# A change to a kernel

A Trainium2 kernel in Tile for eight cores. Each change is traced through the code before it is run; then its result is given, and at the end why.

## The inputs

From the reference program:

~~~python
kernel_name = 'mk_adaln_d1_jaxref_r8_cfa9b4'
~~~

The reference program's inputs, by name, type and shape, before any split over the cores:

~~~text
L0_attn_x: bfloat16 [16, 256, 128]
L0_attn_w_qkv: bfloat16 [128, 3072]
L0_attn_w_o: bfloat16 [1024, 128]
L0_attn_log_p: bfloat16 [16, 1, 1]
L0_attn_log_a: bfloat16 [16, 1, 1]
L0_attn_w1: bfloat16 [32, 32]
L0_attn_b1: bfloat16 [32]
L0_attn_w2: bfloat16 [32, 16]
L0_attn_b2: bfloat16 [16]
L0_ffn_gate_w: bfloat16 [8, 128]
L0_ffn_lb_bias: bfloat16 [8]
L0_ffn_expert_gate_w: bfloat16 [8, 64, 128]
L0_ffn_expert_up_w: bfloat16 [8, 64, 128]
L0_ffn_expert_down_w: bfloat16 [8, 128, 64]
L0_ffn_shared_gate_w: bfloat16 [128, 128]
L0_ffn_shared_up_w: bfloat16 [128, 128]
L0_ffn_shared_down_w: bfloat16 [128, 128]
L0_c: bfloat16 [16, 128]
L0_wmod: bfloat16 [128, 768]
~~~

## The kernel

This version passes the check below.

~~~python
import ml_dtypes
import numpy as np
import concourse.bass as bass
from concourse import mybir
F32 = mybir.dt.float32
BF = mybir.dt.bfloat16
HF = mybir.dt.float16
A = mybir.ActivationFunctionType
OP = mybir.AluOpType
AX = mybir.AxisListType
PSUM = bass.MemoryType.PSUM
BIG = 1e30
def input_shard_spec():
    m = ("core_a", "core_b", "hbm")
    return {"L0_attn_x": (m, None, None), "L0_c": (m, None)}
def _tables():
    d = np.arange(64)
    inv = 1.0 / 10000.0 ** (np.arange(0, 64, 2, dtype=np.float32) / 64.0)
    ang = np.arange(256, dtype=np.float32)[None, :] * inv[d % 32][:, None].astype(np.float32)
    cos, sin = np.cos(ang), np.sin(ang)
    sin = np.where((d < 32)[:, None], -sin, sin)
    cos, sin = np.tile(cos, (2, 1)), np.tile(sin, (2, 1))
    p = np.arange(128)
    m = np.arange(256)
    dist8 = np.abs(p[:, None] % 8 + 248 - m[None, :])
    future = np.where(m[None, :] - 248 > p[:, None] % 8, -BIG, 0.0)
    dist4 = np.abs(p[:, None] % 4 + 252 - np.arange(260)[None, :])
    cf = np.concatenate([dist8, future, dist4], 1).astype(np.float32)
    ident = np.eye(128)
    e8 = (p[:, None] == p[None, :] // 8) * 1.0
    e4 = (p[:, None] == np.arange(64)[None, :] // 4) * 1.0
    f4 = (p[:, None] == p[None, :] // 4) * 1.0
    mask8 = (p[:, None] % 8 == np.arange(8)[None, :]) * 1.0
    mask2 = np.concatenate([(p[:, None] % 4 + 4 * h == np.arange(8)[None, :]) * 1.0 for h in range(2)], 1)
    mask4 = (p[:, None] % 4 == np.arange(4)[None, :]) * 1.0
    cb = np.concatenate([ident, cos * 0.125, cos, sin * 0.125, sin, e8, e4, f4, mask8, mask2, mask4], 1)
    ex1 = (np.arange(8)[:, None] == np.arange(512)[None, :] // 64) * 1.0
    exn = np.where(np.arange(8)[:, None] == np.arange(512)[None, :] // 64, -BIG, 0.0)
    return cf, cb.astype(np.float16), np.concatenate([exn, ex1], 1).astype(ml_dtypes.bfloat16)
def kernel(tc, ins, outs):
    nc = tc.nc
    x, c = ins["L0_attn_x"], ins["L0_c"]
    cf_np, cb_np, exn_np = _tables()
    cf_d = nc.inline_tensor(cf_np, name="tab_f")
    cb_d = nc.inline_tensor(cb_np, name="tab_b")
    exn_d = nc.inline_tensor(exn_np, name="tab_x")
    out = outs[0]
    with (
        tc.tile_pool(name="one", bufs=1) as one,
        tc.tile_pool(name="two", bufs=2) as two,
        tc.tile_pool(name="pS", bufs=3, space=PSUM) as pS,
        tc.tile_pool(name="pH", bufs=3, space=PSUM) as pH,
        tc.tile_pool(name="pM", bufs=2, space=PSUM) as pM,
        tc.manual_schedule(engines={mybir.EngineType.Activation}),
    ):
        def misc(dt=F32, n=512):
            return pM.tile([128, n], dt, name="misc", tag="misc")
        def hbank():
            return pH.tile([128, 512], F32, name="hb", tag="hb")
        def sbank():
            return pS.tile([128, 512], F32, name="S", tag="S")
        nc.scalar.preload_act_table_set("natural_log_exp_and_others")
        xs = one.tile([128, 2, 2, 128], BF, name="xs")
        wqkv = one.tile([128, 3072], BF, name="wqkv")
        cT = one.tile([128, 2], BF, name="cT")
        wmod = one.tile([128, 768], BF, name="wmod")
        cbt = one.tile([128, cb_np.shape[1]], HF, name="cbt")
        cft = one.tile([128, cf_np.shape[1]], F32, name="cft")
        prm = one.tile([16, 3], BF, name="prm")
        w1a = one.tile([16, 32], BF, name="w1a")
        w1b = one.tile([16, 32], BF, name="w1b")
        w2 = one.tile([32, 16], BF, name="w2")
        b1t = one.tile([128, 32], BF, name="b1t")
        nc.sync.dma_start(out=xs[:].rearrange("p b k h -> p (b k) h"), in_=x[:, :, :].flatten_outer_dims().rearrange("(n p) h -> p n h", p=128))
        nc.scalar.dma_start(out=cT[:], in_=c[:, :].rearrange("b h -> h b"))
        nc.sync.dma_start(out=cbt[:], in_=cb_d[:, :])
        nc.scalar.dma_start(out=wqkv[:, 1024:2048], in_=ins["L0_attn_w_qkv"][:, 1024:2048])
        nc.sync.dma_start(out=wmod[:], in_=ins["L0_wmod"][:, :])
        nc.scalar.dma_start(out=wqkv[:, 0:1024], in_=ins["L0_attn_w_qkv"][:, 0:1024])
        nc.sync.dma_start(out=prm[:, 0:1], in_=ins["L0_attn_log_p"][:, 0, :])
        nc.sync.dma_start(out=prm[:, 1:2], in_=ins["L0_attn_log_a"][:, 0, :])
        nc.sync.dma_start(out=prm[:, 2:3], in_=ins["L0_attn_b2"][:].unsqueeze(1))
        nc.sync.dma_start(out=w1a[:], in_=ins["L0_attn_w1"][0:16, :])
        nc.sync.dma_start(out=w1b[:], in_=ins["L0_attn_w1"][16:32, :])
        nc.sync.dma_start(out=w2[:], in_=ins["L0_attn_w2"][:, :])
        nc.sync.dma_start(out=cft[:], in_=cf_d[:, :])
        nc.sync.dma_start(out=b1t[64:65, :], in_=ins["L0_attn_b1"][:].unsqueeze(0))
        nc.sync.dma_start(out=wqkv[:, 2048:3072], in_=ins["L0_attn_w_qkv"][:, 2048:3072])
        wo = one.tile([128, 8, 128], BF, name="wo")
        nc.sync.dma_start(out=wo[:], in_=ins["L0_attn_w_o"][:, :].rearrange("(k p) h -> p k h", p=128))
        wg = one.tile([128, 5, 128], BF, name="wg")
        wu = one.tile([128, 5, 128], BF, name="wu")
        wd = one.tile([128, 8, 64], BF, name="wd")
        wds = one.tile([128, 128], BF, name="wds")
        nc.sync.dma_start(out=wg[:, 0:4, :], in_=ins["L0_ffn_expert_gate_w"][:, :, :].rearrange("(k e) i h -> (e i) k h", e=2))
        nc.sync.dma_start(out=wg[:, 4, :], in_=ins["L0_ffn_shared_gate_w"][:, :])
        nc.sync.dma_start(out=wu[:, 0:4, :], in_=ins["L0_ffn_expert_up_w"][:, :, :].rearrange("(k e) i h -> (e i) k h", e=2))
        nc.sync.dma_start(out=wu[:, 4, :], in_=ins["L0_ffn_shared_up_w"][:, :])
        nc.sync.dma_start(out=wd[:], in_=ins["L0_ffn_expert_down_w"][:, :, :].rearrange("e h i -> h e i"))
        nc.sync.dma_start(out=wds[:], in_=ins["L0_ffn_shared_down_w"][:, :])
        exn = one.tile([8, 1024], BF, name="exn")
        nc.sync.dma_start(out=exn[:], in_=exn_d[:, :])
        gw = one.tile([8, 128], BF, name="gw")
        nc.sync.dma_start(out=gw[:], in_=ins["L0_ffn_gate_w"][:, :])
        lb = one.tile([1, 8], BF, name="lb")
        nc.sync.dma_start(out=lb[:], in_=ins["L0_ffn_lb_bias"][:].unsqueeze(0))
        o = 0
        def cut(n):
            nonlocal o
            r = cbt[:, o:o + n]
            o += n
            return r
        ident, cosqh, coskh, sinq, sink = cut(128), cut(256), cut(256), cut(256), cut(256)
        e8, e4, f4, mask8, mask2, mask4 = cut(128), cut(64), cut(128), cut(8), cut(16), cut(4)
        dist8, future, dist4 = cft[:, 0:256], cft[:, 256:512], cft[:, 512:772]
        QZ = one.tile([128, 2, 32, 4, 48], HF, name="QZ")
        Kr = one.tile([128, 8, 2, 256], HF, name="Kr")
        Va = one.tile([128, 2, 2, 16, 65], HF, name="Va")
        NP = 3
        Pt = [one.tile([128, 2, 256], HF, name=f"Pt{i}") for i in range(NP)]
        identb = one.tile([128, 128], BF, name="identb")
        nc.vector.tensor_copy(identb[:], ident)
        eps = one.tile([128, 1], F32, name="eps")
        nc.vector.memset(eps[:], -0.5)
        def layernorm(src, dst, n, act=False):
            st = two.tile([128, n, 6], F32, name="st")
            mv = two.tile([128, n, 2], F32, name="mv")
            for i in range(n):
                nc.vector.bn_stats(st[:, i, :], src[:, i, :])
            for i in range(n):
                nc.vector.bn_aggr(mv[:, i, :], st[:, i, :])
            ve = two.tile([128, n], F32, name="ve")
            nc.vector.tensor_scalar(ve[:], mv[:, :, 1], 1e-5, None, OP.add)
            rs = two.tile([128, n], F32, name="rs")
            if act:
                nc.scalar.activation(rs[:], ve[:], A.Ln)
                nc.scalar.activation(rs[:], rs[:], A.Exp, scale=-0.5)
            else:
                nc.gpsimd.tensor_tensor(rs[:], ve[:], eps[:, 0:1].broadcast_to([128, n]), OP.pow)
            for i in range(n):
                nc.vector.tensor_scalar(dst[:, i, :], src[:, i, :], mv[:, i, 0:1], rs[:, i:i + 1], OP.subtract, OP.mult)
        ec = one.tile([128, 2], F32, name="ec")
        nc.scalar.activation(ec[:], cT[:], A.Exp, scale=-1.0)
        nc.vector.tensor_scalar(ec[:], ec[:], 1.0, None, OP.add)
        nc.vector.reciprocal(ec[:], ec[:])
        sc = one.tile([128, 2], HF, name="sc")
        nc.vector.tensor_tensor(sc[:], ec[:], cT[:], OP.mult)
        xh = one.tile([128, 4, 128], HF, name="xh")
        layernorm(xs.rearrange("p b k h -> p (b k) h"), xh, 4, True)
        for k in range(2):
            for q in range(4):
                nc.gpsimd.memset(QZ[:, k, 8 * q:8 * q + 8].bitcast(F32), 0.0)
        nc.gpsimd.memset(Va[:, :, :, :, 64:65], 1.0)
        for t in Pt:
            nc.gpsimd.memset(t[:].bitcast(F32), 0.0)
        pm = misc()
        for i, ch in enumerate((0, 1, 3, 4)):
            nc.tensor.matmul(pm[:, 2 * i:2 * i + 2], wmod[:, ch * 128:ch * 128 + 128], sc[:], start=True, stop=True)
        modT = one.tile([128, 4, 2], F32, name="modT")
        pmv = pm[:, 0:8].rearrange("p (i b) -> p i b", b=2)
        nc.vector.tensor_copy(modT[:], pmv)
        nc.vector.tensor_scalar(modT[:, 1, :], pmv[:, 1, :], 1.0, None, OP.add)
        nc.vector.tensor_scalar(modT[:, 3, :], pmv[:, 3, :], 1.0, None, OP.add)
        wsw = one.tile([128, 2048], BF, name="wsw")
        wv = wqkv[:, 0:2048].rearrange("p (c s d) -> p c s d", s=2, d=32)
        sv = wsw.rearrange("p (c s d) -> p c s d", s=2, d=32)
        for c0 in (16, 0):
            nc.vector.tensor_copy(sv[:, c0:c0 + 16, 0, :], wv[:, c0:c0 + 16, 1, :])
            nc.vector.tensor_copy(sv[:, c0:c0 + 16, 1, :], wv[:, c0:c0 + 16, 0, :])
        hT = one.tile([128, 2, 2, 128], HF, name="hT")
        px = misc(HF, 1024)
        for i in range(4):
            nc.tensor.transpose(px[:, i * 128:i * 128 + 128], xh[:, i, :], ident)
        pxv = px[:, 0:512].rearrange("p (b k t) -> p b k t", k=2, b=2)
        for b in range(2):
            nc.vector.tensor_scalar(hT[:, :, b, :], pxv[:, b, :, :], modT[:, 1, b:b + 1], modT[:, 0, b:b + 1], OP.mult, OP.add)
        KF = one.tile([128, 256], F32, name="KF")
        KT4 = one.tile([128, 260], HF, name="KT4")
        W1S = one.tile([128, 2, 32, 4], HF, name="W1S")
        W2S = one.tile([128, 2, 16, 8], HF, name="W2S")
        W1K = one.tile([128, 32, 4], HF, name="W1K")
        HK = one.tile([128, 260], F32, name="HK")
        def tables():
            pw = misc()
            nc.tensor.matmul(pw[:, 0:32], e8[0:16, :], w1a[:], start=True, stop=True)
            nc.tensor.matmul(pw[0:64, 32:64], e4[0:16, :], w1b[:], start=True, stop=True, skip_group_check=True)
            nc.tensor.matmul(pw[:, 64:80], f4[0:32, :], w2[:], start=True, stop=True, skip_group_check=True)
            for hf in range(2):
                nc.vector.tensor_tensor(
                    W1S[:, hf], pw[:, 0:32].unsqueeze(2).broadcast_to([128, 32, 4]),
                    mask8[:, 4 * hf:4 * hf + 4].unsqueeze(1).broadcast_to([128, 32, 4]), OP.mult)
                nc.vector.tensor_tensor(
                    W2S[:, hf], pw[:, 64:80].unsqueeze(2).broadcast_to([128, 16, 8]),
                    mask2[:, 8 * hf:8 * hf + 8].unsqueeze(1).broadcast_to([128, 16, 8]), OP.mult)
            nc.vector.tensor_tensor(
                W1K[0:64], pw[0:64, 32:64].unsqueeze(2).broadcast_to([64, 32, 4]),
                mask4[0:64].unsqueeze(1).broadcast_to([64, 32, 4]), OP.mult)
            pe = misc()
            nc.tensor.matmul(pe[:, 0:3], e8[0:16, :], prm[:], start=True, stop=True)
            nc.tensor.matmul(pe[0:64, 3:6], e4[0:16, :], prm[:], start=True, stop=True, skip_group_check=True)
            pp = one.tile([128, 6], F32, name="pp")
            nc.vector.memset(pp[:], 0.0)
            nc.vector.tensor_copy(pp[:, 0:3], pe[:, 0:3])
            nc.vector.tensor_copy(pp[0:64, 3:6], pe[0:64, 3:6])
            sp = one.tile([128, 6], F32, name="sp")
            nc.vector.scalar_tensor_tensor(sp[:], pp[:], -1.0, pp[:], OP.mult, OP.max)
            yield
            nc.gpsimd.tensor_tensor(future, future, pp[:, 2:3].broadcast_to([128, 256]), OP.add)
            nc.scalar.activation(sp[:], sp[:], A.Exp, scale=-1.0)
            nc.scalar.activation(sp[:], sp[:], A.Ln, bias=1.0)
            nc.vector.scalar_tensor_tensor(sp[:], pp[:], 0.0, sp[:], OP.max, OP.add)
            npc = one.tile([128, 6], F32, name="npc")
            nc.vector.tensor_scalar(npc[:], sp[:], -1.0, None, OP.mult)
            yield
            nc.scalar.activation(KF[:], dist8, A.Ln, scale=sp[:, 1:2], bias=1.0)
            nc.vector.scalar_tensor_tensor(KF[:], KF[:], npc[:, 0:1], future, OP.mult, OP.add)
            l4 = one.tile([128, 260], F32, name="l4")
            nc.scalar.activation(l4[0:64, :], dist4[0:64, :], A.Ln, scale=sp[0:64, 4:5], bias=1.0)
            nc.vector.memset(KT4[64:96, :], 1.0)
            nc.vector.tensor_scalar(KT4[0:64, :], l4[0:64, :], npc[0:64, 3:4], None, OP.mult)
            yield
            nc.scalar.activation(W1K[64:65], b1t[64:65].unsqueeze(2).broadcast_to([1, 32, 4]), A.Copy)
            yield
            ph = misc()
            nc.tensor.matmul(ph[:, 0:260], W1K[0:65].rearrange("p c r -> p (c r)"), KT4[0:65, :], start=True, stop=True)
            nc.scalar.activation(HK[:], ph[:, 0:260], A.Copy)
            yield
        def warm(rhs, bank=hbank):
            nc.tensor.matmul(bank()[:, 0:rhs.shape[-1]], ident, rhs, start=True, stop=True)
        def rope(blk, pair, isk, bank, pool2, heat=False):
            csh = (coskh if isk else cosqh)[:, blk * 128:blk * 128 + 128]
            sn = (sink if isk else sinq)[:, blk * 128:blk * 128 + 128]
            r = two.tile([128, 2, 2, 2, 128], HF, name="r", bufs=4)
            t1 = two.tile([128, 2, 2, 128], HF, name="t1", bufs=4)
            t2 = two.tile([128, 2, 2, 128], HF, name="t2", bufs=4)
            for s in range(2):
                pq = bank()
                cc = (8 if isk else 0) + 2 * pair + s
                rhs = hT[:, blk].rearrange("p b t -> p (b t)")
                nc.tensor.matmul(pq[:, 0:256], wqkv[:, cc * 128:cc * 128 + 128], rhs, start=True, stop=True)
                nc.tensor.matmul(pq[:, 256:512], wsw[:, cc * 128:cc * 128 + 128], rhs, start=True, stop=True)
                nc.scalar.activation(r[:, s].rearrange("p q b t -> p (q b t)"), pq[:], A.Copy)
                yield
            nc.vector.tensor_tensor(t1[:], r[:, :, 0], csh.unsqueeze(1).unsqueeze(1).broadcast_to([128, 2, 2, 128]), OP.mult)
            e2 = nc.gpsimd if pool2 else nc.vector
            e2.tensor_tensor(t2[:], r[:, :, 1], sn.unsqueeze(1).unsqueeze(1).broadcast_to([128, 2, 2, 128]), OP.mult)
            if heat:
                for t in (t1, t2):
                    warm(t.rearrange("p s b t -> p (s b t)"), bank)
            if isk:
                nc.gpsimd.tensor_tensor(Kr[:, 2 * pair:2 * pair + 2, :, blk * 128:blk * 128 + 128], t1[:], t2[:], OP.add)
            else:
                for hh in range(2):
                    pr = slice(64 * hh, 64 * hh + 64)
                    dst = QZ[pr, blk, :, pair, :].rearrange("p n (s c) -> p s n c", s=3)[:, 0:3:2, :, 8 * hh:8 * hh + 8]
                    nc.vector.tensor_tensor(dst, t1[pr].rearrange("p s b (g i) -> p s (b g) i", i=8),
                                            t2[pr].rearrange("p s b (g i) -> p s (b g) i", i=8), OP.add)
            yield
        def vproj(blk, eng):
            for b in range(2):
                for s in range(2):
                    pv = misc()
                    nc.tensor.matmul(pv[:], hT[:, blk, b, :], wqkv[:, 2048 + 512 * s:2560 + 512 * s], start=True, stop=True)
                    dst, src = Va[:, blk, b, 8 * s:8 * s + 8, 0:64], pv.rearrange("p (h d) -> p h d", d=64)
                    if eng == "act":
                        nc.scalar.activation(dst, src, A.Copy)
                    else:
                        nc.vector.tensor_copy(dst, src)
                    yield
        Ts, Sb, Xb, Gb = {}, {}, {}, {}
        def unit_a(g, act):
            n = 8 * (g + 1)
            S = sbank()
            for b in range(2):
                for t in range(4):
                    for k in range(2):
                        lhsT = QZ[:, g // 16, 16 * b + g % 16, t, 16 * k:16 * k + 32]
                        nc.tensor.matmul(
                            S[32 * t:32 * t + 32, b * n:b * n + n], lhsT, Kr[:, 2 * t + k, b, 0:n],
                            start=(b == 0 and k == 0), stop=False, tile_position=(0, 32 * t), skip_group_check=True)
            X = two.tile([128, 512], HF, name="X", bufs=3)
            if act:
                nc.scalar.activation(X[:, 0:2 * n], S[:, 0:2 * n], A.Copy)
            else:
                nc.vector.tensor_copy(X[:, 0:2 * n], S[:, 0:2 * n])
            Sb[g], Xb[g] = S, X
        def unit_b(g, dve):
            n = 8 * (g + 1)
            X = Xb.pop(g)
            G = two.tile([128, 2, 512], HF, name="G", bufs=3)
            for hf in range(2):
                H = hbank()
                m0 = (252 if hf == 0 else 248) - 8 * g
                add = dve and hf == 1
                if not add:
                    nc.tensor.matmul(H[:, 0:2 * n], W1K[0:65].rearrange("p c r -> p (c r)"),
                                     KT4[0:65, m0:m0 + n].unsqueeze(1).broadcast_to([65, 2, n]), start=True, stop=False)
                nc.tensor.matmul(H[:, 0:2 * n], W1S[:, hf].rearrange("p c r -> p (c r)"), X[:, 0:2 * n], start=add, stop=True)
                if add:
                    HB = two.tile([128, 512], F32, name="HB")
                    nc.vector.tensor_tensor(HB[:, 0:2 * n].rearrange("p (b n) -> p b n", b=2), H[:, 0:2 * n].rearrange("p (b n) -> p b n", b=2),
                                            HK[:, m0:m0 + n].unsqueeze(1).broadcast_to([128, 2, n]), OP.add)
                    nc.scalar.activation(G[:, hf, 0:2 * n], HB[:, 0:2 * n], A.Gelu)
                else:
                    nc.scalar.activation(G[:, hf, 0:2 * n], H[:, 0:2 * n], A.Gelu)
            Gb[g] = G
        def unit_c(g):
            n = 8 * (g + 1)
            S, G = Sb.pop(g), Gb.pop(g)
            for hf in range(2):
                nc.tensor.matmul(S[:, 0:2 * n], W2S[:, hf].rearrange("p h r -> p (h r)"), G[:, hf, 0:2 * n],
                                 start=False, stop=hf == 1, skip_group_check=True)
            T = one.tile([128, 2, 8 * (g % 16 + 17)], F32, name=f"T{g % 16}", tag=f"T{g % 16}")[:, :, 0:n]
            mx = one.tile([128, 2], F32, name=f"mx{g}")
            for b in range(2):
                nc.vector.tensor_tensor_reduce(
                    T[:, b, :], S[:, b * n:b * n + n], KF[:, 248 - 8 * g:248 - 8 * g + n], -1.0, 3e38, OP.add, OP.min, mx[:, b:b + 1])
            (nc.vector if g < 16 else nc.gpsimd).tensor_tensor(T, T, mx.unsqueeze(2).broadcast_to([128, 2, n]), OP.subtract)
            Ts[g] = T
        PT = [one.tile([128, 2, k + 1, 16, 128], HF, name=f"PT{k}") for k in range(2)]
        def unit_exp(g, bs=(0, 1)):
            n = 8 * (g + 1)
            P = Pt[g % NP]
            b0, b1 = bs[0], bs[-1] + 1
            nc.scalar.activation(P[:, b0:b1, 0:n], Ts[g][:, b0:b1, :], A.Exp, scale=-1.0)
            k = g // 16
            pb = hbank()
            pt = pb.bitcast(HF)[:, 0:512].rearrange("p (b j t) -> p b j t", b=2, j=2)
            for b in bs:
                for jb in range(k + 1):
                    nc.tensor.transpose(pt[:, b, jb, :], P[:, b, jb * 128:jb * 128 + 128], ident)
            ii = 8 * (g % 16)
            for b in bs:
                nc.vector.tensor_copy(
                    PT[k][:, b, :, :, ii:ii + 8], pt[:, b, 0:k + 1, :].rearrange("p j (h i) -> p j h i", i=8))
        woG = one.tile([128, 2, 8, 128], HF, name="woG")
        dwG = one.tile([128, 2, 5, 128], HF, name="dwG")
        wgT = one.tile([128, 5, 128], BF, name="wgT")
        wuT = one.tile([128, 5, 128], BF, name="wuT")
        gwT = one.tile([128, 8], BF, name="gwT")
        def prep():
            pg = misc()
            for b in range(2):
                for i, ch in enumerate((2, 5)):
                    nc.tensor.matmul(pg[:, b * 256 + i * 128:b * 256 + i * 128 + 128], sc[:, b:b + 1].broadcast_to([128, 128]),
                                     wmod[:, ch * 128:ch * 128 + 128], start=True, stop=True)
            mg = two.tile([128, 512], F32, name="HB")
            sg = two.tile([128, 512], F32, name="HB")
            gab = one.tile([128, 2, 2, 128], HF, name="gab")
            nc.scalar.activation(mg[:], pg[:], A.Abs)
            nc.vector.tensor_scalar(mg[:], mg[:], 0.25, None, OP.max)
            nc.vector.tensor_scalar(sg[:], pg[:], 0.0, 2.0, OP.is_ge, OP.mult)
            nc.vector.scalar_tensor_tensor(gab.rearrange("p b i h -> p (b i h)"), sg[:], -1.0, mg[:], OP.add, OP.mult)
            yield
            for b in range(2):
                nc.gpsimd.tensor_tensor(woG[:, b], wo[:], gab[:, b, 0].unsqueeze(1).broadcast_to([128, 8, 128]), OP.mult)
            for src, dst in ((wg, wgT), (wu, wuT)):
                pw_ = misc(BF, 1024)
                for i in range(5):
                    nc.tensor.transpose(pw_[:, i * 128:i * 128 + 128], src[:, i, :], identb[:])
                nc.scalar.activation(dst.rearrange("p k h -> p (k h)"), pw_[:, 0:640], A.Copy)
            yield
            pd = misc(BF, 1024)
            for i in range(4):
                nc.tensor.transpose(pd[:, i * 128:i * 128 + 128], wd[:, 2 * i:2 * i + 2, :].rearrange("p e i -> p (e i)"), identb[:])
            nc.tensor.transpose(pd[:, 512:640], wds[:], identb[:])
            for b in range(2):
                nc.vector.scalar_tensor_tensor(
                    dwG[:, b], pd[:, 0:640].rearrange("p (k h) -> p k h", k=5), 0.5,
                    gab[:, b, 1].unsqueeze(1).broadcast_to([128, 5, 128]), OP.mult, OP.mult)
            yield
            pgw = misc(BF, 1024)
            nc.tensor.transpose(pgw[:, 0:8], gw[:], identb[0:8, 0:8])
            nc.vector.tensor_copy(gwT[:], pgw[:, 0:8])
            yield
        x1 = one.tile([128, 2, 2, 128], F32, name="x1")
        hid = one.tile([128, 2, 5, 2, 128], HF, name="hid")
        stat = one.tile([128, 2, 2, 16], HF, name="stat")
        ones = one.tile([128, 128], HF, name="ones")
        onesb = one.tile([1, 128], BF, name="onesb")
        nc.vector.memset(onesb[:], 1.0)
        x1h = one.tile([128, 2, 2, 128], HF, name="x1h")
        nc.vector.memset(ones[:], 1.0)
        def attn_out(k, bank, ev, bs=(0, 1)):
            for b in bs:
                On = two.tile([128, 16, 64], HF, name="On")
                for h0, h1 in ((0, 6), (6, 11), (11, 16)):
                    nh = h1 - h0
                    po = bank()
                    pov = po[:, 0:nh * 65].rearrange("p (h d) -> p h d", d=65)
                    for h in range(h0, h1):
                        for jb in range(k + 1):
                            nc.tensor.matmul(pov[:, h - h0, :], PT[k][:, b, jb, h, :], Va[:, jb, b, h, :], start=jb == 0, stop=jb == k)
                    ri = two.tile([128, 6], F32, name="ri")
                    nc.vector.reciprocal(ri[:, 0:nh], pov[:, :, 64])
                    nc.vector.tensor_tensor(On[:, h0:h1, :], pov[:, :, 0:64], ri[:, 0:nh].unsqueeze(2).broadcast_to([128, nh, 64]), OP.mult)
                    yield
                pot = bank().bitcast(HF)
                for i in range(8):
                    nc.tensor.transpose(pot[:, i * 128:i * 128 + 128], On[:, 2 * i:2 * i + 2, :].rearrange("p h d -> p (h d)"), ident)
                OT = two.tile([128, 8, 128], HF, name="OT")
                if ev == "act":
                    nc.scalar.activation(OT.rearrange("p k t -> p (k t)"), pot[:], A.Copy)
                elif ev == "dve":
                    nc.vector.tensor_copy(OT.rearrange("p k t -> p (k t)"), pot[:])
                else:
                    nc.vector.tensor_copy(OT[:, 0:4].rearrange("p k t -> p (k t)"), pot[:, 0:512])
                    nc.scalar.activation(OT[:, 4:8].rearrange("p k t -> p (k t)"), pot[:, 512:1024], A.Copy)
                yield
                pa = bank()
                for i in range(8):
                    nc.tensor.matmul(pa[:, 0:128], OT[:, i, :], woG[:, b, i, :], start=i == 0, stop=i == 7)
                nc.vector.tensor_tensor(x1[:, k, b, :], pa[:, 0:128], xs[:, b, k, :], OP.add)
                nc.gpsimd.tensor_copy(x1h[:, k, b, :], x1[:, k, b, :])
                yield
        def ffn(k, bank):
            xh2 = two.tile([128, 2, 128], HF, name="xh2")
            layernorm(x1[:, k], xh2, 2)
            yield
            h2 = two.tile([128, 2, 128], HF, name="h2")
            pl = bank()
            for b in range(2):
                nc.tensor.matmul(pl[:, 8 * b:8 * b + 8], onesb[:], lb[:], start=b == 0, stop=False, skip_group_check=True)
            ph = bank().bitcast(HF)
            for b in range(2):
                nc.tensor.transpose(ph[:, b * 128:b * 128 + 128], xh2[:, b, :], ident)
                nc.vector.tensor_scalar(h2[:, b, :], ph[:, b * 128:b * 128 + 128], modT[:, 3, b:b + 1], modT[:, 2, b:b + 1], OP.mult, OP.add)
                nc.tensor.matmul(pl[:, 8 * b:8 * b + 8], h2[:, b, :], gwT[:], start=False, stop=b == 1, skip_group_check=True)
            yield
            sg = two.tile([128, 2, 8], F32, name="sg")
            nc.scalar.activation(sg[:], pl[:, 0:16].rearrange("p (b e) -> p b e", b=2), A.Tanh, scale=0.5)
            nc.vector.tensor_scalar(sg[:], sg[:], 1.0, 0.5, OP.add, OP.mult)
            m8 = two.tile([128, 2, 8], F32, name="m8")
            rp = two.tile([128, 2, 8], F32, name="rp")
            for b in range(2):
                nc.vector.max(m8[:, b, :], sg[:, b, :])
            dn = two.tile([128, 2], F32, name="dn")
            nc.vector.scalar_tensor_tensor(dn[:], m8[:, :, 0], 1e-8, m8[:, :, 1], OP.add, OP.add)
            nc.vector.memset(m8[:, :, 2:8], -1.0)
            for b in range(2):
                nc.vector.match_replace(rp[:, b, :], m8[:, b, :], sg[:, b, :], -1.0)
            nsel = two.tile([128, 2, 8], BF, name="nsel")
            nc.vector.tensor_scalar(nsel[:], rp[:], 0.0, None, OP.is_ge)
            pn = bank().bitcast(BF)
            for b in range(2):
                nc.tensor.transpose(pn[0:8, b * 128:b * 128 + 128], nsel[:, b, :], identb[:])
            nsT = two.tile([8, 256], BF, name="nsT")
            nc.vector.tensor_copy(nsT[:], pn[0:8, 0:256])
            nc.vector.tensor_scalar(stat[:, k, :, 8:16], rp[:], 0.0, None, OP.is_lt)
            nc.vector.reciprocal(dn[:], dn[:])
            for b in range(2):
                nc.vector.scalar_tensor_tensor(stat[:, k, b, 0:8], sg[:, b, :], dn[:, b:b + 1], stat[:, k, b, 8:16], OP.mult, OP.mult)
            yield
            h2f = h2.rearrange("p b t -> p (b t)")
            def gate_up(ck):
                pg = bank()
                gt = pg[:, 0:256]
                masked = ck < 4
                nc.tensor.matmul(gt, wgT[:, ck, :], h2f, start=True, stop=not masked, skip_group_check=True)
                if masked:
                    nc.tensor.matmul(gt, exn[:, ck * 128:ck * 128 + 128], nsT[:], start=False, stop=True, skip_group_check=True)
                nc.tensor.matmul(pg[:, 256:512], wuT[:, ck, :], h2f, start=not masked, stop=True, skip_group_check=True)
                return pg
            prev = None
            for ck in range(6):
                cur = gate_up(ck) if ck < 5 else None
                if prev is not None:
                    th = two.tile([128, 256], F32, name="th")
                    nc.scalar.activation(th[:], prev[:, 0:256], A.Tanh, scale=0.5)
                    nc.vector.scalar_tensor_tensor(th[:], th[:], 1.0, prev[:, 0:256], OP.add, OP.mult)
                    nc.vector.tensor_tensor(hid[:, k, ck - 1].rearrange("p b t -> p (b t)"), th[:], prev[:, 256:512], OP.mult)
                prev = cur
                yield
        def ffn_late(b, bank, mid=None):
            k = 1
            xh2 = two.tile([128, 1, 128], HF, name="xl")
            layernorm(x1[:, k, b:b + 1], xh2, 1)
            yield
            h2 = two.tile([128, 128], HF, name="hl")
            pl = bank()
            nc.tensor.matmul(pl[:, 0:8], onesb[:], lb[:], start=True, stop=False, skip_group_check=True)
            ph = bank().bitcast(HF)
            nc.tensor.transpose(ph[:, 0:128], xh2[:, 0, :], ident)
            nc.vector.tensor_scalar(h2[:], ph[:, 0:128], modT[:, 3, b:b + 1], modT[:, 2, b:b + 1], OP.mult, OP.add)
            nc.tensor.matmul(pl[:, 0:8], h2[:], gwT[:], start=False, stop=True, skip_group_check=True)
            yield
            sg = two.tile([128, 8], F32, name="sl")
            nc.scalar.activation(sg[:], pl[:, 0:8], A.Tanh, scale=0.5)
            groups = ((0, 1), (2, 3), (4,))
            pgs = []
            def gate_up(cks):
                pg = bank()
                m = len(cks)
                for j, ck in enumerate(cks):
                    nc.tensor.matmul(pg[:, j * 128:j * 128 + 128], wgT[:, ck, :], h2[:], start=j == 0, stop=False, skip_group_check=True)
                for j, ck in enumerate(cks):
                    nc.tensor.matmul(pg[:, (m + j) * 128:(m + j) * 128 + 128], wuT[:, ck, :], h2[:], start=False, stop=j == m - 1, skip_group_check=True)
                return pg
            nc.vector.tensor_scalar(sg[:], sg[:], 1.0, 0.5, OP.add, OP.mult)
            m8 = two.tile([128, 8], F32, name="ml")
            rp = two.tile([128, 8], F32, name="rl")
            nc.vector.max(m8[:], sg[:])
            dn = two.tile([128, 1], F32, name="dl")
            nc.vector.scalar_tensor_tensor(dn[:], m8[:, 0:1], 1e-8, m8[:, 1:2], OP.add, OP.add)
            nc.vector.memset(m8[:, 2:8], -1.0)
            nc.vector.match_replace(rp[:], m8[:], sg[:], -1.0)
            sel = two.tile([128, 8], BF, name="el")
            nc.vector.tensor_scalar(sel[:], rp[:], 0.0, None, OP.is_lt)
            nc.vector.tensor_scalar(stat[:, k, b, 8:16], rp[:], 0.0, None, OP.is_lt)
            nc.vector.reciprocal(dn[:], dn[:])
            nc.vector.scalar_tensor_tensor(stat[:, k, b, 0:8], sg[:], dn[:], sel[:], OP.mult, OP.mult)
            pgs = [gate_up(groups[0])]
            pn = bank().bitcast(BF)
            nc.tensor.transpose(pn[0:8, 0:128], sel[:], identb[:])
            nsT = two.tile([8, 128], BF, name="nl")
            nc.vector.tensor_copy(nsT[:], pn[0:8, 0:128])
            yield
            if mid:
                mid()
            hm = one.tile([128, 4, 128], HF, name=f"hm{b}")
            for gi, cks in enumerate(groups):
                pg = pgs[gi]
                m = len(cks)
                w = m * 128
                if gi < 2:
                    pgs.append(gate_up(groups[gi + 1]))
                th = two.tile([128, 256], F32, name="th")
                u = two.tile([128, 256], HF, name="u")
                v = two.tile([128, 256], HF, name="v")
                nc.scalar.activation(th[:, 0:w], pg[:, 0:w], A.Tanh, scale=0.5)
                nc.scalar.activation(u[:, 0:w], pg[:, w:2 * w], A.Copy)
                nc.vector.scalar_tensor_tensor(v[:, 0:w], th[:, 0:w], 1.0, pg[:, 0:w], OP.add, OP.mult)
                dst = hm[:, 2 * gi:2 * gi + 2, :].rearrange("p k t -> p (k t)") if gi < 2 else hid[:, k, 4, b, :]
                nc.vector.tensor_tensor(dst, v[:, 0:w], u[:, 0:w], OP.mult)
                yield
            mk = two.tile([128, 4, 128], HF, name="mk")
            pk = bank()
            for j in range(4):
                nc.tensor.matmul(pk[:, j * 128:j * 128 + 128], exn[:, 512 + j * 128:640 + j * 128], nsT[:], start=j == 0, stop=j == 3, skip_group_check=True)
            nc.scalar.activation(mk.rearrange("p k t -> p (k t)"), pk[:], A.Copy)
            nc.vector.tensor_tensor(hid[:, k, 0:4, b, :], hm[:], mk[:], OP.mult)
            yield
        def run(g):
            for _ in g:
                pass
        def chain(*gens):
            for g in gens:
                yield from g
        def step(g, n=1):
            for _ in range(n):
                next(g, None)
        def mlp_phase(gs, side, per, act, dve, ahead=0):
            gs = list(gs)
            if not ahead:
                unit_a(gs[0], act)
            for i, g in enumerate(gs):
                if i + 1 < len(gs):
                    unit_a(gs[i + 1], act)
                unit_b(g, dve)
                if i:
                    unit_c(gs[i - 1])
                step(side, per)
            unit_c(gs[-1])
            run(side)
        cyc = [0]
        def anybank():
            cyc[0] += 1
            return (sbank, hbank, misc)[cyc[0] % 3]()
        tb = tables()
        step(tb)
        for i in range(4):
            run(rope(0, i, True, anybank, i > 0))
            warm(wqkv[:, 0:512])
            run(rope(0, i, False, anybank, False, i == 3))
            warm(wqkv[:, 0:512])
            if i != 2:
                step(tb)
        side = chain(*[rope(1, i, isk, misc, isk) for i in range(4) for isk in (True, False)], vproj(0, "act"), prep(), tb)
        mlp_phase(range(0, 16), side, 2, False, False)
        side = vproj(1, "act")
        for g in range(0, 16):
            unit_exp(g)
            step(side, 1)
        run(side)
        mlp_phase(range(16, 24), chain(attn_out(0, misc, "dve")), 2, True, True)
        side = ffn(0, misc)
        for g in range(16, 24):
            unit_exp(g)
            step(side)
            if g == 21:
                unit_a(24, False)
        run(side)
        mlp_phase(range(24, 32), iter(()), 1, True, True, 1)
        for g in range(24, 32):
            unit_exp(g, (0,))
        side = attn_out(1, anybank, "dve", (0,))
        for g in range(24, 32):
            unit_exp(g, (1,))
            if g % 2 == 0:
                step(side)
        run(side)
        mine = one.tile([128, 8], F32, name="mine")
        every = one.tile([128, 8, 8], F32, name="every")
        def exchange():
            pst = anybank()
            for i in range(4):
                nc.tensor.matmul(pst[:, 0:16], ones[:], stat[:, i // 2, i % 2, :], start=i == 0, stop=i == 3)
            psv = pst[:, 0:16].rearrange("p (f e) -> p f e", e=2)
            for e in range(2):
                nc.vector.tensor_copy(mine[64 * e:64 * e + 64, :], psv[64 * e:64 * e + 64, :, e])
            with tc.collective(replica_groups=[list(range(8))], shared_outs=[every[:]], sems=1) as cc:
                (sem,) = cc.sems
                inc = cc.remote_dma_broadcast_einops(every[:], mine[:], remote_sem=sem, repeat="R p f -> S p R f")
                cc.wait_inc(sem, inc, acquire=[every[:]])
        at, f0, f1 = attn_out(1, anybank, "both", (1,)), ffn_late(0, anybank), ffn_late(1, anybank, exchange)
        for it in (f0, at, at, f0, at, f0, at, f0, at, f0, f1, f0, f1, f0, f1, f0):
            step(it)
        run(f0)
        run(f1)
        tot = one.tile([128, 2, 4], F32, name="tot")
        nc.vector.tensor_reduce(tot.rearrange("p s c -> p (s c)"), every[:].rearrange("p r f -> p f r"), axis=AX.X, op=OP.add)
        cnt = one.tile([128, 4], F32, name="cnt")
        nc.vector.tensor_scalar(cnt[:], tot[:, 1, :], 1.0, None, OP.max)
        nc.vector.reciprocal(cnt[:], cnt[:])
        wm = one.tile([128, 4], F32, name="wm")
        nc.vector.tensor_tensor(wm[:], cnt[:], tot[:, 0, :], OP.mult)
        dwS = one.tile([128, 2, 4, 128], HF, name="dwS")
        nc.vector.tensor_scalar(dwS[:, :, 0, :], dwG[:, :, 0, :], wm[:, 0:1], None, OP.mult)
        nc.vector.tensor_scalar(dwS[:, :, 1, :], dwG[:, :, 1, :], wm[:, 1:2], None, OP.mult)
        nc.scalar.activation(dwS[:, :, 2, :], dwG[:, :, 2, :], A.Copy, scale=wm[:, 2:3])
        nc.vector.tensor_scalar(dwS[:, :, 3, :], dwG[:, :, 3, :], wm[:, 3:4], None, OP.mult)
        fin = one.tile([128, 2, 256], BF, name="fin")
        full = [one.tile([128, 8, 256], BF, name=f"full{b}") for b in range(2)]
        for b in range(2):
            pf = anybank()
            for par in range(2):
                for k in range(2):
                    dst = pf[64 * k:64 * k + 64, par * 128:par * 128 + 128]
                    nc.tensor.matmul(dst, ident[:, par::2], x1h[:, k, b, :], start=par == 0, stop=False, tile_position=(0, 64 * k), skip_group_check=True)
            for ck in (4, 0, 1, 2, 3):
                for par in range(2):
                    for k in range(2):
                        dst = pf[64 * k:64 * k + 64, par * 128:par * 128 + 128]
                        rhs = dwS[:, b, ck, :] if ck < 4 else dwG[:, b, 4, :]
                        nc.tensor.matmul(dst, hid[:, k, ck, b, par::2], rhs, start=False, stop=ck == 3 and par == 1, tile_position=(0, 64 * k), skip_group_check=True)
            if b:
                nc.scalar.activation(fin[:, b, :], pf[:, 0:256], A.Copy)
            else:
                nc.vector.tensor_copy(fin[:, b, :], pf[:, 0:256])
        with tc.collective(replica_groups=[list(range(8))], shared_outs=[full[0][:], full[1][:]], sems=2) as cc:
            incs = [cc.remote_dma_broadcast_einops(full[b][:], fin[:, b, :], remote_sem=cc.sems[b], repeat="R p f -> S p R f") for b in range(2)]
            for b in range(2):
                cc.wait_inc(cc.sems[b], incs[b], acquire=[full[b][:]])
        ov = out[:, :, :].rearrange("(r b) (p t) h -> b p r (t h)", b=2, t=2)
        for b in range(2):
            nc.sync.dma_start(out=ov[b], in_=full[b][:])
~~~

## The check

Each version is built for the chip and then run in the instruction-level simulator with its race detector on. The run must end, and the outputs must be finite and agree with the reference within bounds. A version can fail by a data race, a semaphore race, a deadlock, NaN or inf, wrong values, a read of memory that it has not written, or a refusal by the build. The simulator fills memory that was never written with NaN and refuses most reads of bytes that still belong to an earlier tile. Tile gives a tile its slot at its first write; tiles of one tag take their slots in the order in which the code first writes them, while other ready work may be reordered; a deadlock over slots is found when the kernel is built.

## Change 1, to the kernel above

~~~diff
--- before.py
+++ after.py
@@ -279,6 +279,8 @@
                             S[32 * t:32 * t + 32, b * n:b * n + n], lhsT, Kr[:, 2 * t + k, b, 0:n],
                             start=(b == 0 and k == 0), stop=False, tile_position=(0, 32 * t), skip_group_check=True)
             X = two.tile([128, 512], HF, name="X", bufs=3)
+            if g < 3:
+                nc.gpsimd.memset(X[:].bitcast(F32), 0.0)
             if act:
                 nc.scalar.activation(X[:, 0:2 * n], S[:, 0:2 * n], A.Copy)
             else:
@@ -286,7 +288,7 @@
             Sb[g], Xb[g] = S, X
         def unit_b(g, dve):
             n = 8 * (g + 1)
-            X = Xb.pop(g)
+            X = Xb["last"] = Xb.pop(g)
             G = two.tile([128, 2, 512], HF, name="G", bufs=3)
             for hf in range(2):
                 H = hbank()
@@ -329,6 +331,7 @@
             for b in bs:
                 for jb in range(k + 1):
                     nc.tensor.transpose(pt[:, b, jb, :], P[:, b, jb * 128:jb * 128 + 128], ident)
+            nc.tensor.matmul(pb[:, 256:512], ident, P[:, bs[0], :], start=True, stop=True)
             ii = 8 * (g % 16)
             for b in bs:
                 nc.vector.tensor_copy(
@@ -562,6 +565,8 @@
                 step(side, per)
             unit_c(gs[-1])
             run(side)
+            for _ in range(4):
+                warm(Xb["last"][:, 0:512])
         cyc = [0]
         def anybank():
             cyc[0] += 1
@@ -586,11 +591,12 @@
         side = ffn(0, misc)
         for g in range(16, 24):
             unit_exp(g)
-            step(side)
+            if g in (16, 18):
+                step(side)
             if g == 21:
                 unit_a(24, False)
-        run(side)
-        mlp_phase(range(24, 32), iter(()), 1, True, True, 1)
+        step(side)
+        mlp_phase(range(24, 32), side, 1, True, True, 1)
         for g in range(24, 32):
             unit_exp(g, (0,))
         side = attn_out(1, anybank, "dve", (0,))
~~~

### Trace

1. The diff, hunk by hunk.
   - `unit_a`: for g = 0, 1, 2 a GpSimd memset of all of `X` (pool `two`, tag `X`, 3 slots, [128,512] HF, 1024 bytes per partition).
   - `unit_b`: the popped `X` is also kept as `Xb["last"]`.
   - `unit_exp`: a new matmul into `pb[:, 256:512]` (tag `hb`), reading `P[:, bs[0], :]`.
   - `mlp_phase`: four `warm(Xb["last"][:, 0:512])` at its end, each on a new `hb` bank.
   - Main body: `ffn(0, misc)` is stepped at g = 16 and 18 and once after the loop; its remainder becomes the `side` of the third `mlp_phase`.

2. The memset of `X`. `X[:].bitcast(F32)` is [128,256] F32 in SBUF, which GpSimd may write. The evacuation `X[:, 0:2 * n]` by DVE follows on the same tile, so Tile orders the two writes. For g = 0, 1, 2 the whole 1024-byte row is written under that tile's own name. For g ≥ 3 the only write is the evacuation, so columns 0:2n are written and nothing else. This is sound in itself, and it fixes which bytes each later tile owns.

3. `Xb["last"]`. Does the extra key disturb the dictionary? `Xb.pop(g)` uses integer keys, and "last" is only overwritten. When `mlp_phase` over 0..15 ends, the last `unit_b` call was g = 15, so `Xb["last"]` is X15. At the end of the second phase it is X23, and of the third X31. The reference extends the life of a slot only until the warms. With three slots, X16 and X17 have others to take, and the warms wait on nothing later than themselves. No slot cycle follows.

4. The new matmul in `unit_exp`. `pb` is one F32 bank of 512 columns; `pt` is HF columns 0:512, which are F32 columns 0:256. The matmul fills 256:512, so the bytes are disjoint.
   - Its `start=True` clears the bank's written-bits. The Trainium skill's PSUM page says that clears bits and not data, and the transposes never accumulate, so nothing is lost.
   - A TensorE write and the DVE copy out of the same bank could collide. They are accesses to one tile in one bank, and Tile serializes two engines on a bank within a tensor; the matmul is also issued before the copies.
   - Who wrote `P[:, bs[0], 0:256]`? `Pt[i]` are three `one` tiles with names of their own, never reallocated, each cleared by `nc.gpsimd.memset(t[:].bitcast(F32), 0.0)`. With g = 0 the exp writes columns 0:8 and the rest are zeros of the same tile. With g = 24 and `bs=(0,)` the row read is b = 0, columns 0:200 fresh and the rest an older finite value.
   - Moving width is 256, fp16 on both sides, output F32. This closes.

5. The warms. `warm(rhs)` issues `nc.tensor.matmul(bank()[:, 0:512], ident, rhs, start=True, stop=True)`. Output of 512 F32 columns is exactly one bank, and four `hb` tiles pass through three slots with no reader to hold them. Operand dtypes are both fp16. The shape and the bank are fine.

6. Who writes the columns that the warm reads? Question: is X15 whole? Trace the last trip of the first phase: `unit_a(15, False)` has n = 8 * 16 = 128, so `nc.vector.tensor_copy(X[:, 0:2 * n], S[:, 0:2 * n])` writes columns 0:256. `if g < 3` is false at 15, so no memset. The warm reads 0:512. Columns 256:512, bytes 512 to 1023 of the row, were never written as X15.

7. Do the zeros from g < 3 cover them? The three memsets wrote tiles X0, X1 and X2. X15 is a different tile from `two.tile([128, 512], HF, name="X", bufs=3)`, whose slot was passed on through X3 to X14, none of which writes past column 240 (X14: n = 120, 2n = 240). The bytes 512 to 1023 of that slot still belong to one of the first tiles, or, if a freed slot was reused before the third was taken, possibly to something never cleared. Either way they are not X15's. The check refuses most reads of bytes that still belong to an earlier tile. This differs from `Pt` in step 4, where the cleared tile itself is the one read.

8. A middle case of the same read: at the end of the second phase X23 has n = 192, 2n = 384, so columns 384:512 are foreign again. At the end of the third, X31 has n = 256, 2n = 512, and the read is whole. The first phase meets it first.

9. The `ffn` move. Its yields are: layernorm, h2 and logits, routing, then six for ck = 0..5. The steps at 16, 18 and after the loop take the first three; the third phase makes eight `step(side, 1)` calls, which run the six and finish, and `run(side)` is then empty.
   - `misc` has two banks: at trip ck, `cur` and `prev` are both live, and `gate_up(ck+1)` comes after the readers of ck − 1. No other user of `misc` runs in that phase, since `unit_a` uses `S` and `unit_b` uses `hb`.
   - `pl` lives from the second step to the third, whose tanh comes before `pn` is taken.
   - `h2`, `nsT` and `th` sit under their own tags, untouched by `unit_a`, `unit_b` and `unit_c`. `hid[:, 0]` is read only in the final loop, and `stat[:, 0]` is written in step three, well before `exchange`.
   - Activation order is manual, and tanh simply stands between Gelus in program order; each waits on producers issued earlier. No cycle appears.

10. Weighing. The memset, the `Pt` matmul, the bank use and the moved `ffn` all close. The warm after the first `mlp_phase` reads 256 columns of X15 that nothing writes in X15, on every schedule, and it comes before any other suspect place. The warm's result is never used, so no wrong value would reach the output; the read itself is what should be refused. The forecast is a stop at that read.

Verdict before the run: it reads memory that it has not written, or goes out of bounds (chance of passing: 5 in 100).

### Result

The version read memory that it had not written, or went out of bounds.

~~~text
concourse.bass_interp.WorkerFailure: Worker process crashed during simulation: 1 (exit code 1), 2 (exit code 1), 3 (exit code 1), 4 (exit code 1), 5 (exit code 1), 6 (exit code 1), 7 (exit code 1), 8 (exit code 1)
Worker 1 raised RuntimeError: Attempt to read data for sbuf tensor X_1064 (id: 169) accessed memory that's potentially conflicting with
- X_431 (line 281, id: 90)
(The other workers' errors are in this exception's `raised`, and on stderr.)
~~~

## Trying a fix

Steps 6 to 8 found it: likely X_1064 is X15, whose columns 256:512 nobody writes, and the message's X_431, allocated at line 281, is an earlier tile still owning such bytes. Each phase's warms must read only the 16 * (g + 1) columns its last evacuation wrote.

~~~diff
--- before.py
+++ after.py
@@ -567,5 +567,5 @@
             run(side)
             for _ in range(4):
-                warm(Xb["last"][:, 0:512])
+                warm(Xb["last"][:, 0:16 * (gs[-1] + 1)])
         cyc = [0]
         def anybank():
~~~

The warms now read 256, 384 and 512 columns of X15, X23 and X31, exactly what each evacuation wrote, so all three phases are mended. `warm` sizes its output from `rhs.shape[-1]`, and no space is added. The remaining risk is a fault hidden behind the first: the extra matmul in `unit_exp`, or the moved `ffn` with two `misc` banks. Both recount cleanly, so a pass is likely. Chance of passing: 90 in 100.

The patched version passed the check.

The pass confirms that narrowing the warms removes the refused read, and that nothing behind it fails; it was not run on a chip. The words "all three phases are mended" count one phase too many: the warms after the third phase read 512 columns of X31 before and after the patch, and its evacuation wrote all 512, so only the first two phases needed mending. The patch cures the fault. It gives up 256 columns per warm after the first phase and 128 after the second. "must read only" is too strong: clearing all of `X` for every g would also do. The memset under `if g < 3` stays, though no read needs its zeros.

## Why change 1 failed

Ownership of bytes goes by tile, not by slot, so zeros written under an earlier tile of tag `X` do not serve a later one. The check states the rule that decides: it refuses most reads of bytes that still belong to an earlier tile. Before the change, `unit_b` read only `X[:, 0:2 * n]`, the columns just evacuated.

On a chip the warm result lands in an `hb` bank nobody reads, and the first matmul or transpose into each later tile in that bank has `start=True`, so stale fp16 values would harm no output; only the checker objects. Not run.

The trace in hindsight. The forecast was right. Steps 6 and 7 decided it, and the message names another `X` as the old owner, which fits the first of the two cases in step 7.

Step 8 recounts correctly: 384 of 512 for g = 23, 512 for g = 31. Step 5's "Operand dtypes are both fp16" holds: `ident` and `X` are both HF. Step 9's account of the moved `ffn` is consistent with the patched version, which keeps that move and the added `pb[:, 256:512]` matmul of step 4, and passed.

To carry over. When an added read touches a rotating tile, in whole or in part, check that this very tile wrote every column read; a memset of earlier tiles of the tag does not carry over with the slot.
